# A change to a kernel

A Trainium2 kernel in raw Bass. Each change is traced through the code before it is run; then its result is given, and at the end why.

## The inputs

From the reference program:

~~~python
kernel_name = 'mk_xattn_ffn_d2_seqx_r4_8f97bb'
~~~

The reference program's inputs, by name, type and shape:

~~~text
x: float32 [32, 128, 256]
ctx_1024: float32 [32, 128, 256]
itok_BxS2_0_31: int32 [32, 128]
mask_BxS2_ff1: float32 [32, 128]
L0_xattn_Wq: float32 [256, 256]
L0_xattn_bq: float32 [256]
L0_xattn_Wk: float32 [256, 256]
L0_xattn_bk: float32 [256]
L0_xattn_Wv: float32 [256, 256]
L0_xattn_bv: float32 [256]
L0_xattn_Wo: float32 [256, 256]
L0_xattn_bo: float32 [256]
L0_ffn_router_w: float32 [8, 256]
L0_ffn_w1: float32 [8, 1024, 256]
L0_ffn_w2: float32 [8, 256, 1024]
L0_ffn_expert_scale: float32 [8]
L1_xattn_Wq_c: float32 [256, 256]
L1_xattn_bq_c: float32 [256]
L1_xattn_Wk_s: float32 [256, 256]
L1_xattn_bk_s: float32 [256]
L1_xattn_Wv_s: float32 [256, 256]
L1_xattn_bv_s: float32 [256]
L1_xattn_Wq_s: float32 [256, 256]
L1_xattn_bq_s: float32 [256]
L1_xattn_Wk_c: float32 [256, 256]
L1_xattn_bk_c: float32 [256]
L1_xattn_Wv_c: float32 [256, 256]
L1_xattn_bv_c: float32 [256]
L1_xattn_Wg: float32 [256, 512]
L1_xattn_bg: float32 [256]
L1_ffn_Wg: float32 [256, 8]
L1_ffn_bg: float32 [8]
L1_ffn_W1: float32 [8, 256, 1024]
L1_ffn_W2: float32 [8, 256, 1024]
L1_ffn_W3: float32 [8, 1024, 256]
~~~

## The kernel

This version passes the check below. Parts that the changes do not touch are left out, as marked.

~~~python
from contextlib import ExitStack
import concourse.bass as bass
import concourse.mybir as mybir
ALU = mybir.AluOpType
ACT = mybir.ActivationFunctionType
AX = mybir.AxisListType
F32, F16, I32, U32 = mybir.dt.float32, mybir.dt.float16, mybir.dt.int32, mybir.dt.uint32
P = 128
NB = 32
D = 256
DC = D // P
HEADS, HD = 16, 16
# ... lines 13 to 35 left out
def build(nc, a, out):
    with ExitStack() as ctx:
# ... lines 38 to 79 left out
        psum = ctx.enter_context(nc.psum_tensor("psum", [P, 8, 512], F32))
# ... lines 81 to 109 left out
        def due(v):
            return not isinstance(v, int) or v > 0
# ... lines 112 to 186 left out
        def first_attention():
# ... lines 188 to 260 left out
            lg_done, top_steps, top_done, hot_steps, hot_ready = (psem(n) for n in ("lg_done", "top_steps", "top_done", "hot_steps", "hot_ready"))
            cnt_done, cnt_read, slot_steps, slot_ready, slots_kept = (psem(n) for n in (
                "cnt_done", "cnt_read", "slot_steps", "slot_ready", "slots_kept"))
# ... lines 264 to 273 left out
            def inside(b):
                return 0 <= b < NB
            def last_of(b):
                if not inside(b):
                    return None
                g, j, n = group_of[b]
                return g if j == n - 1 else None
            def weights_of(b):
                if b == NB - 1:
                    return SINGLE
                return last_of(b) if b < NB - RG else None
# ... lines 285 to 485 left out
            def a_act(act):
# ... lines 487 to 525 left out
                        if b == 0:
                            act.wait_ge(kv_const, 48)
                        if due(b - 1):
                            act.wait_ge(st_done[NR - 1], b - 1)
                        for c in range(DC):
                            i = act.activation(kT[:, b % 2, c, :], psum[:, 1, c * P:(c + 1) * P], ACT.Identity, bias=bk[:, c:c + 1])
                        i.then_inc(k_ready, 1)
                def v_out(b):
                    if inside(b):
                        if due(b - 2):
                            act.wait_ge(u_done, b - 2)
                        act.activation(v32[:, b % 3, :, 0:HD], psum[:, 1, 256:512].rearrange("p (h d) -> p h d", h=HEADS), ACT.Copy).then_inc(v_ready, 1)
                def mT_out(b):
                    if inside(b):
                        act.wait_ge(mt_done, b + 1)
                        act.activation(mT[:, :], psum[:, SB, 0:P // 2].bitcast(F16), ACT.Copy).then_inc(mT_ready, 1)
                def cexp(b):
                    if inside(b):
                        act.wait_ge(m_ready, b + 1)
                        if due(b - 1):
                            act.wait_ge(att_ready, b - 1)
                        m = mexp[:, :].rearrange("p (r x) -> p r x", r=NR)[:, :, 0:HB].rearrange("p r (c e) -> p r c e", c=DC)
                        act.activation(cneg[:, b % 2, :].rearrange("p (c r e) -> p r c e", c=DC, r=NR), m, ACT.Exp, scale=-1.0,
                                       bias=negrow[:, b % 3, 0:1]).then_inc(c_ready, 1)
                def expo(b, r):
                    if inside(b):
                        act.wait_ge(st_done[r], b + 1)
                        if b == 0:
                            act.wait_ge(col_ready, 1)
                        if due(b):
                            for j in range(4):
                                act.wait_ge(pv_done[j], b)
                        act.activation(pT[:, r, :, :].rearrange("p j q -> p (j q)"), psum[:, SB + r, :], ACT.Exp,
                                       bias=amc[:, b:b + 1]).then_inc(exp_done[r], 1)
                def pvT_out(b):
                    if inside(b):
                        for j in range(4):
                            act.wait_ge(pv_done[j], b + 1)
                        if due(b):
                            act.wait_ge(back_done, b)
                        act.activation(oT[:, :, :].rearrange("p t q -> p (t q)"), psum[:, 7, :], ACT.Copy).then_inc(pvT_ready, 1)
                def oT_out(b):
                    if inside(b):
                        act.wait_ge(ot_done, b + 1)
                        if due(b):
                            act.wait_ge(out_done, b)
                        act.activation(attT[:, :, :].rearrange("p c t -> p (c t)"), psum[:, 7, 0:D], ACT.Copy).then_inc(oT_ready, 1)
                def high(b):
                    if inside(b):
                        act.wait_ge(stage_ld[b % 2], nth(b))
                        act.activation(piece(arena, b, 0), stage[:, b % 2, :], ACT.Copy, scale=W_SCALE).then_inc(stage_hi, 1)
                def normalise_x1(b):
                    if inside(b):
                        p = b % 2
                        act.wait_ge(n2_rstd, 3 * b + 3)
                        act.wait_ge(x1_ready, b + 1)
                        if due(b - 1):
                            act.wait_ge(xs_st[p], nth(b - 2))
                            act.wait_ge(x2t_done, b - 1)
                        act.activation(xn2[:, p, :], xnew[:, p, :], ACT.Identity, bias=rstd2[:, p, 1:2],
                                       scale=rstd2[:, p, 0:1]).then_inc(xn2_ready, 1)
                def x2T_out(b):
                    if inside(b):
                        act.wait_ge(x2t_done, b + 1)
                        if due(b):
                            act.wait_ge(lg_done, b)
                        act.activation(xn2T[:, :, :].rearrange("p c t -> p (c t)"), psum[:, 1, 0:D], ACT.Copy).then_inc(x2T_ready, 1)
                def expert_exp(g):
                    n = WGROUPS[g][1]
                    act.wait_ge(d8_ready, g + 1 if g < SINGLE else len(GROUPS))
                    if due(g):
                        act.wait_ge(prob_ready, g)
                    act.activation(ge8[:, 0:n, :], gd8[:, 0:n, :], ACT.Exp).then_inc(e8_ready, 1)
                def second_exp(g):
                    n = WGROUPS[g][1]
                    act.wait_ge(prob_ready, g + 1)
                    if due(g):
                        act.wait_ge(w_ready, g)
                    act.activation(gsec[:, 0:n], gz[:, 2, 0:n], ACT.Exp).then_inc(sec_ready, 1)
                for b in range(-3, NB + 7):
                    k_out(b + 1)
                    v_out(b + 1)
                    q_out(b + 1)
                    pvT_out(b - 1)
                    x2T_out(b - 3)
                    high(b)
                    xnT_out(b + 2)
                    mT_out(b)
                    cexp(b)
                    expo(b, 0)
                    expo(b, 1)
                    expo(b, 2)
                    expo(b, 3)
                    oT_out(b - 1)
                    normalise_x(b + 3)
                    normalise_x1(b - 2)
                    if b in (NB, NB + 2):
                        turn_act(act, b - NB)
                        turn_act(act, b - NB + 1)
                    if weights_of(b - 3) is not None:
                        expert_exp(weights_of(b - 3))
                    if weights_of(b - 4) is not None:
                        second_exp(weights_of(b - 4))
            def a_pe(pe):
                pe.wait_ge(ident_ready, 1)
                pe.wait_ge(rowf_ready, 1)
                pe.wait_ge(row_ld, 32)
                for k in range(2):
                    i = pe.transpose(psum[:, 2, k * NB:(k + 1) * NB], rows_f[:, k, :], ident[0:NB, 0:NB])
                i.then_inc(rowt_done, 1)
                def penalty(b, r, n):
                    seg = slice(b % RB * P, (b % RB + 1) * P)
                    first, second = (code[32 * r:32 * r + n, (b // RB) % 2, i, seg] for i in range(2))
                    pe.matmul(psum[:, SB + r, :].rearrange("p (j k) -> p j k", j=HB), first, rows(second, HB), start=True, stop=False)
                def scores(b):
                    if inside(b):
                        p = b % 2
                        pe.wait_ge(q_ready, b + 1)
                        pe.wait_ge(k_ready, b + 1)
                        pe.wait_ge(code_ld[(b // RB) % 2], 16 * NR * (b // (2 * RB) + 1))
                        for r in range(NR):
                            if due(b):
                                pe.wait_ge(exp_done[r], b)
                            penalty(b, r, NC)
                        for c in range(DC):
                            for e in range(2):
                                for r in range(NR):
                                    g = slice(32 * r, 32 * r + 32)
                                    j = 2 * c + e
                                    i = pe.matmul(psum[:, SB + r, j * P:(j + 1) * P], qeo[g, p, c, e, :], kT[g, p, c, :],
                                                  start=False, stop=(j == HB - 1))
                                    if j == HB - 1:
                                        i.then_inc(s_done[r], 1)
                def transpose_m(b):
                    if inside(b):
                        pe.wait_ge(m_ready, b + 1)
                        pe.transpose(psum[:, SB, 0:P // 2].bitcast(F16), mexp[:, :], ident16[:, :]).then_inc(mt_done, 1)
                def scores_t(b):
                    if inside(b):
                        p = b % 2
                        if b == 0:
                            pe.wait_ge(sel_ready, 1)
                        for r in (1, 2, 3, 0):
                            if r == 0:
                                pe.wait_ge(mT_ready, b + 1)
                            penalty(b, r, NC - 1)
                        for j in range(HB):
                            for r in range(NR):
                                g = slice(32 * r, 32 * r + 32)
                                pe.matmul(psum[:, SB + r, j * P:(j + 1) * P], msel[g, j, :], mT[g, :], start=False, stop=False)
                        for c in range(DC):
                            for r in range(NR):
                                g = slice(32 * r, 32 * r + 32)
                                i = pe.matmul(psum[:, SB + r, 2 * c * P:(2 * c + 2) * P], kT[g, p, c, :],
                                              qeo[g, p, c, :, :].rearrange("p e q -> p (e q)"), start=False, stop=(c == DC - 1))
                                if c == DC - 1:
                                    i.then_inc(st_done[r], 1)
                def values(b):
                    if inside(b):
                        for r in range(NR):
                            pe.wait_ge(exp_done[r], b + 1)
                        pe.wait_ge(v_ready, b + 1)
                        for h in range(HEADS):
                            c, r, e, t, j = h // 8, (h % 8) // 2, h % 2, h // 4, h % 4
                            i = pe.matmul(psum[32 * j:32 * j + 32, 7, t * P:(t + 1) * P], v32[:, b % 3, h, :], pT[:, r, 2 * c + e, :],
                                          start=True, stop=True)
                            if t == 3:
                                i.then_inc(pv_done[j], 1)
                def transpose_back(b):
                    if inside(b):
                        pe.wait_ge(pvT_ready, b + 1)
                        for t in range(4):
                            i = pe.transpose(psum[:, 7, t * P:(t + 1) * P], oT[:, t, :], ident[:, :])
                        i.then_inc(back_done, 1)
                def unseen(b):
                    if inside(b):
                        if b == 0:
                            pe.wait_ge(made, 2)
                            pe.wait_ge(bo_ready, 1)
                        pe.wait_ge(mask_ready, b + 1)
                        if due(b):
                            pe.wait_ge(x1_ready, b)
                        pe.matmul(psum[:, 2, 0:HEADS * (HD + 1)].rearrange("p (h d) -> p h d", h=HEADS), other[:, b % 3, :], v32[:, b % 3, :, 0:HD + 1],
                                  start=True, stop=True).then_inc(u_done, 1)
                def transpose_x(b):
                    if inside(b):
                        pe.wait_ge(xn_ready, b + 1)
                        if due(b):
                            pe.wait_ge(q_ready, b)
                        for c in range(DC):
                            i = pe.transpose(psum[:, 0, c * P:(c + 1) * P], xn[:, c * P:(c + 1) * P], ident[:, :])
                        i.then_inc(xt_done, 1)
                def project_q(b):
                    if inside(b):
                        pe.wait_ge(xnT_ready, b + 1)
                        if b == 0:
                            pe.wait_ge(q_const, 32)
                        for o in range(DC):
                            for c in range(DC):
# ... lines 725 to 731 stand in the diff
                            pe.wait_ge(kv_const, 48)
                        if due(b):
                            pe.wait_ge(k_ready, b)
# ... lines 735 to 747 stand in the diff
                def transpose_o(b):
                    if inside(b):
                        pe.wait_ge(att_ready, b + 1)
                        for c in range(DC):
                            i = pe.transpose(psum[:, 7, c * P:(c + 1) * P], att[:, c * P:(c + 1) * P], ident[:, :])
                        i.then_inc(ot_done, 1)
                def project_o(b):
                    if inside(b):
                        pe.wait_ge(oT_ready, b + 1)
                        for c in range(DC):
                            i = pe.matmul(psum[:, 2, 0:D], attT[:, c, :], wo[:, c, :], start=(c == 0), stop=(c == DC - 1))
                        i.then_inc(out_done, 1)
                def transpose_x1(b):
                    if inside(b):
                        pe.wait_ge(xn2_ready, b + 1)
                        if b + 5 <= NB:
                            pe.wait_ge(k_ready, b + 5)
                            pe.wait_ge(v_ready, b + 5)
                        else:
                            pe.wait_ge(top_done, b)
                            if last_of(b - 2) is not None and count_bank(last_of(b - 2)) == 1:
                                pe.wait_ge(cnt_read, last_of(b - 2) + 1)
                        for c in range(DC):
                            i = pe.transpose(psum[:, 1, c * P:(c + 1) * P], xn2[:, b % 2, c * P:(c + 1) * P], ident[:, :])
                        i.then_inc(x2t_done, 1)
                def logits(b):
                    if inside(b):
                        pe.wait_ge(x2T_ready, b + 1)
                        if due(b):
                            pe.wait_ge(top_done, b)
                        for c in range(DC):
                            i = pe.matmul(psum[:, 1, 256:256 + E], xn2T[:, c, :], wr[:, c, :], start=(c == 0), stop=(c == DC - 1))
                        i.then_inc(lg_done, 1)
                def count(g, b):
                    n, bank = GROUPS[g][1], count_bank(g)
                    at, to, _ = place(g)
                    if bank == 0:
                        pe.wait_ge(q_ready, NB)
                    elif inside(b):
                        pe.wait_ge(x2T_ready, b + 1)
                    pe.wait_ge(hot_ready, g + 1)
                    if due(g):
                        pe.wait_ge(cnt_read, g)
                    cum, tot = 264, 264 + RG * E
                    pe.matmul(psum[:, bank, cum:cum + n * E], tri16[:, :], ghots16[:, at:to, :].rearrange("p j e -> p (j e)"), start=True, stop=(n == 1))
                    for j in range(n - 1):
                        o = psum[:, 1, cum + (j + 1) * E:cum + n * E].rearrange("p (j e) -> p j e", e=E)
                        pe.matmul(o, ones16[:, :], rows(ghots16[:, j, :], n - 1 - j), start=False, stop=(j == n - 2))
                    for j in range(n):
                        i = pe.matmul(psum[:, bank, tot:tot + E], ones16[:, :], ghots16[:, at + j, :], start=(j == 0), stop=(j == n - 1))
                    i.then_inc(cnt_done, 1)
                def values_bias():
                    pe.wait_ge(a_const, 96)
                    pe.wait_ge(col_ready, 1)
                    for c in range(DC):
                        i = pe.matmul(psum[:, 2, 0:D], bvc[:, c:c + 1].to_broadcast([P, P]), wo[:, c, :], start=(c == 0), stop=(c == DC - 1))
                    i.then_inc(bo_done, 1)
                for b in range(-3, NB + 6):
                    scores(b)
                    values(b - 1)
                    transpose_x1(b - 3)
                    unseen(b - 1)
                    transpose_x(b + 2)
                    transpose_back(b - 1)
                    if last_of(b - 4) is not None:
                        count(last_of(b - 4), b - 3)
                    logits(b - 3)
                    if b == NB:
                        turn_pe(pe, 0)
                        turn_pe(pe, 1)
# ... lines 818 to 825 stand in the diff
                    project_q(b + 2)
                    project_o(b - 1)
            def a_dve(dve, tables):
                dve.wait_ge(ident_ready, 1)
                by_row = ident[:, :].rearrange("p (r x) -> p r x", r=NR)
                dve.tensor_reduce(even[:, :], by_row[:, :, 0:HD], AX.XY, ALU.add)
                dve.tensor_reduce(pick[:, :], by_row[:, :, 0:HB].rearrange("p r j -> p j r"), AX.X, ALU.add).then_inc(sel_steps, 1)
                dve.wait_ge(sel_steps, 1)
                dve.tensor_scalar(qscale[:, 0:1], even[:, :], HD ** -0.5, None, ALU.mult)
                dve.tensor_scalar(qscale[:, 1:2], even[:, :], -(HD ** -0.5), HD ** -0.5, ALU.mult, ALU.add)
                dve.tensor_scalar(msel[:, :, :], cols(pick[:, :], P), -1.0, None, ALU.mult).then_inc(sel_ready, 1)
                def stats1(b):
                    if inside(b):
                        dve.wait_ge(x_ld[b % 4], 16 * (b // 4 + 1))
                        if due(b - 1):
                            dve.wait_ge(n1_rstd, 3 * (b - 1))
                        if due(b):
                            dve.wait_ge(n1_stat, b)
                        dve.bn_stats(st1[:, :], x8[:, b % 8, :]).then_inc(n1_steps, 1)
                        dve.wait_ge(n1_steps, b + 1)
                        dve.bn_aggr(mv1[:, b % 2, :], st1[:, :]).then_inc(n1_stat, 1)
                def residual(b):
                    if inside(b):
                        p = b % 2
                        dve.wait_ge(out_done, b + 1)
                        dve.wait_ge(res_ready, b + 1)
                        if due(b - 1):
                            dve.wait_ge(x1_st[p], nth(b - 2))
                            dve.wait_ge(xn2_ready, b - 1)
                        dve.tensor_tensor(xnew[:, p, :], psum[:, 2, 0:D], x8[:, b % 8, :], ALU.add).then_inc(x1_ready, 1)
                        dve.wait_ge(x1_ready, b + 1)
                        if due(b):
                            dve.wait_ge(n2_stat, b)
                        dve.bn_stats(st2[:, :], xnew[:, p, :]).then_inc(n2_steps, 1)
                        dve.wait_ge(n2_steps, b + 1)
                        dve.bn_aggr(mv2[:, p, :], st2[:, :]).then_inc(n2_stat, 1)
                def count_unseen(b):
                    if inside(b):
                        dve.wait_ge(mask_ready, b + 1)
                        if due(b):
                            dve.wait_ge(neg_ready, b)
                        dve.tensor_reduce(nother[:, :], other[:, b % 3, :], AX.X, ALU.add).then_inc(neg_steps, 1)
                        dve.wait_ge(neg_steps, 2 * b + 1)
                        dve.tensor_scalar(nother[:, :], nother[:, :], 1e30, -1e30, ALU.mult, ALU.add).then_inc(neg_steps, 1)
                        dve.wait_ge(neg_steps, 2 * b + 2)
                        dve.tensor_scalar(negrow[:, b % 3, :], nother[:, :], NEG, None, ALU.min).then_inc(neg_ready, 1)
                def maxima(b):
                    if inside(b):
                        if due(b):
                            dve.wait_ge(m_ready, b)
                        for r in range(NR):
                            dve.wait_ge(s_done[r], b + 1)
                            i = dve.tensor_reduce(mx[:, r, :], psum[:, SB + r, :].rearrange("p (j k) -> p j k", j=HB), AX.X, ALU.max)
                        i.then_inc(max_steps, 1)
                        dve.wait_ge(max_steps, b + 1)
                        dve.wait_ge(neg_ready, b + 1)
                        if due(b):
                            dve.wait_ge(c_ready, b)
                            dve.wait_ge(mt_done, b)
                        dve.tensor_scalar(mexp[:, :].rearrange("p (r x) -> p r x", r=NR)[:, :, 0:HB], mx[:, :, :],
                                          negrow[:, b % 3, 0:1], None, ALU.max).then_inc(m_ready, 1)
                def combine(b):
                    if inside(b):
                        dve.wait_ge(c_ready, b + 1)
                        dve.wait_ge(u_done, b + 1)
                        dve.wait_ge(back_done, b + 1)
                        if due(b):
                            dve.wait_ge(ot_done, b)
                        n = HEADS * (HD + 1)
                        dve.tensor_tensor(n17[:, :, :], psum[:, 2, 0:n].rearrange("p (h d) -> p h d", h=HEADS),
                                          cols(cneg[:, b % 2, :], HD + 1), ALU.mult).then_inc(comb_steps, 1)
                        dve.wait_ge(comb_steps, 3 * b + 1)
                        dve.tensor_tensor(n17[:, :, :], n17[:, :, :], psum[:, 7, :].rearrange("p (h d) -> p h d", h=HEADS)[:, :, 0:HD + 1], ALU.add).then_inc(comb_steps, 1)
                        dve.wait_ge(comb_steps, 3 * b + 2)
                        dve.reciprocal(rden[:, :], n17[:, :, HD:HD + 1].rearrange("p h a -> p (h a)")).then_inc(comb_steps, 1)
                        dve.wait_ge(comb_steps, 3 * b + 3)
                        dve.tensor_tensor(att[:, :].rearrange("p (h d) -> p h d", h=HEADS), n17[:, :, 0:HD],
                                          cols(rden[:, :], HD), ALU.mult).then_inc(att_ready, 1)
                def low(b):
                    if inside(b):
# ... lines 906 to 908 left out
                def top(b):
                    if inside(b):
# ... lines 911 to 921 left out
                        dve.max_index(gidx[:, at + j, :], gtop[:, at + j, :], psum[:, 1, 256:256 + E]).then_inc(top_done, 1)
                def hots(g):
                    first, n = GROUPS[g]
                    at, to, older = place(g)
                    dve.wait_ge(top_done, first + n)
# ... lines 927 to 939 left out
                def slots_out(g):
# ... lines 941 to 944 left out
                    if due(g):
                        dve.wait_ge(slots_kept, g)
                        dve.wait_ge(cnt_read, g)
# ... lines 948 to 950 left out
                    dve.tensor_tensor(carry[:, :], psum[:, bank, tot:tot + E], carry[:, :], ALU.add).then_inc(cnt_read, 1)
# ... lines 952 to 1020 left out
                for b in range(-3, NB + 7):
                    residual(b - 2)
                    maxima(b)
                    if last_of(b - 4) is not None and b > NB:
                        slots_out(last_of(b - 4))
                        if last_of(b - 4) == len(GROUPS) - 1:
                            tables(dve)
                    top(b - 3)
                    if last_of(b - 4) is not None and b < NB:
                        slots_out(last_of(b - 4))
                    combine(b - 1)
                    if last_of(b - 4) is not None and b == NB:
                        slots_out(last_of(b - 4))
                    if weights_of(b - 5) is not None and weights_of(b - 5) < SINGLE:
                        weights_out(weights_of(b - 5))
                    if last_of(b - 3) is not None:
                        hots(last_of(b - 3))
# ... lines 1038 to 1040 left out
                    if weights_of(b - 4) is not None:
# ... lines 1042 to 1056 left out
        def first_experts():
# ... lines 1058 to 1088 left out
            def inside(j):
                return 0 <= j < N_B
# ... lines 1091 to 1120 left out
            def tables(dve):
# ... lines 1122 to 1127 left out
                for s in (1, 2, 4):
# ... lines 1129 to 1131 left out
                    src, dst = dst, (bend2 if dst is bend else bend)
                assert src is bend
# ... lines 1134 to 1283 left out
                def transpose_x(j):
                    if inside(j):
                        p = j % NT
                        if j == 0:
                            sp.wait_ge(xhi_ready, 1)
                            sp.dma_start_transpose(xT[:, 0, 0, :, :], x16[:, 0, 0, :]).then_inc(xT_high, 16)
                            sp.wait_ge(xlo_ready, 1)
                            sp.dma_start_transpose(xT[:, 0, 1, :, :], x16[:, 0, 1, :]).then_inc(xT_ld[0], 16)
                            return
                        sp.wait_ge(xlo_ready, j + 1)
                        if due(j - NT + 1):
                            sp.wait_ge(up_done, 2 * (j - NT + 1))
                        sp.dma_start_transpose(xT[:, p, :, :, :].rearrange("p h c t -> p (h c) t"),
                                               x16[:, p, :, :].rearrange("p h d -> p (h d)")).then_inc(xT_ld[p], 16)
# ... lines 1298 to 1324 left out
        def second_attention():
# ... lines 1326 to 1375 left out
            n2_steps, n2_stat, n2_rstd, xn2_ready, x2t_done, x2T_ready, lg_done, top_steps, top_done = (psem(f"c_{n}") for n in (
                "n2s", "n2stat", "n2rstd", "xn2", "x2t", "x2T", "lg", "tops", "top"))
            d_ready, ge_ready, hot_steps, hot_ready, cnt_done, cnt_read, slot_steps, slot_ready, w_steps, w_ready = (psem(f"c_{n}") for n in (
# ... lines 1379 to 1384 left out
            def inside(b):
                return 0 <= b < NB
            def last_of(b):
                if not inside(b):
                    return None
                g, j, n = group_of[b]
                return g if j == n - 1 else None
# ... lines 1392 to 1519 left out
            def c_act(act):
# ... lines 1521 to 1589 left out
                def x2T_out(b):
                    if inside(b):
                        act.wait_ge(x2t_done, b + 1)
                        if due(b):
                            act.wait_ge(lg_done, b)
                        act.activation(xn2T[:, :, :].rearrange("p c t -> p (c t)"), psum[:, 3, D:2 * D], ACT.Copy).then_inc(x2T_ready, 1)
# ... lines 1596 to 1607 left out
                for b in range(NB + 3):
                    if last_of(b - 3) is not None:
                        second_exp(last_of(b - 3))
# ... lines 1611 to 1614 left out
                    x2T_out(b - 2)
# ... lines 1616 to 1620 left out
            def c_pe(pe):
# ... lines 1622 to 1630 left out
                def project_v(wt, src, bank):
                    for c in range(DC):
                        i = pe.matmul(psum[:, bank, 0:D + 1], src[:, c, :], wt[:, c, :], start=(c == 0), stop=(c == DC - 1))
                    return i
                def from_ctx(b):
                    if inside(b):
# ... lines 1637 to 1642 left out
                        project_v(wvs, ctxT[:, b % 2, :, :], 2).then_inc(vs_done, 1)
                def transpose_x(b):
                    if inside(b):
                        pe.wait_ge(xn_ready, b + 1)
                        if due(b):
                            pe.wait_ge(xnT_ready, b)
                        if due(b - 1):
                            pe.wait_ge(pT_ready, b - 1)
                        for c in range(DC):
                            i = pe.transpose(psum[:, 4, D + c * P:D + (c + 1) * P], xn[:, c * P:(c + 1) * P], ident[:, :])
                        i.then_inc(xt_done, 1)
# ... lines 1654 to 1726 left out
                def logits(b):
                    if inside(b):
                        pe.wait_ge(x2T_ready, b + 1)
                        if due(b):
                            pe.wait_ge(top_done, b)
                        if last_of(b - 1) is not None:
                            pe.wait_ge(cnt_read, last_of(b - 1) + 1)
# ... lines 1734 to 1736 left out
                def count(g):
                    n = GROUPS[g][1]
                    pe.wait_ge(hot_ready, g + 1)
                    if due(g):
                        pe.wait_ge(cnt_read, g)
# ... lines 1742 to 1756 left out
                for b in range(NB + 3):
                    scores(b)
                    if last_of(b - 3) is not None:
                        count(last_of(b - 3))
# ... lines 1761 to 1769 left out
            def c_dve(dve):
# ... lines 1771 to 1865 left out
                def top(b):
                    if inside(b):
# ... lines 1868 to 1876 left out
                        dve.max_index(gidx[:, j, :], gtop[:, j, :], lg[:, :]).then_inc(top_done, 1)
                def hots(g):
                    first, n = GROUPS[g]
                    dve.wait_ge(top_done, first + n)
# ... lines 1881 to 1905 left out
                def places(g):
# ... lines 1907 to 1909 left out
                    if due(g):
                        dve.wait_ge(cnt_read, g)
# ... lines 1912 to 1914 left out
                    dve.tensor_tensor(carry[:, :], psum[:, 7, tot:tot + E], carry[:, :], ALU.add).then_inc(cnt_read, 1)
# ... lines 1916 to 1939 left out
                for b in range(NB + 3):
                    softmax(b)
                    low_rows(b + 1)
                    g = last_of(b - 3)
                    add_experts(b + 2)
                    normalise(b)
                    if g is not None:
# ... lines 1947 to 1951 left out
                    if g is not None and last_of(b - 2) is not None:
                        slots_out(g)
                    top(b - 2)
                    if last_of(b - 2) is not None:
                        hots(last_of(b - 2))
                    elif g is not None:
# ... lines 1958 to 2056 left out
                def transpose_x(e, p, k):
                    pe.wait_ge(g_ld[p][k], 16 * (e // 2 + 1))
                    if e > 0:
                        pe.wait_ge(xlo, CBLK * e + k)
                    for c in range(DC):
                        i = pe.transpose(turned(e, k)[:, c * P:(c + 1) * P], xg[:, p, k, c * P:(c + 1) * P], ident[:, :])
                    i.then_inc(tx_done, 1)
# ... lines 2064 to 2334 left out
~~~

## The check

Each version is built for the chip and then run in the instruction-level simulator with its race detector on. The run must end, and the outputs must be finite and agree with the reference within bounds. A version can fail by a data race, a semaphore race, a deadlock, NaN or inf, wrong values, a read of memory that it has not written, or a refusal by the build. The simulator fills memory that was never written with NaN and refuses most reads of bytes that still belong to an earlier tile.

## Change 1, to the kernel above

~~~diff
--- before.py
+++ after.py
@@ -725,7 +725,7 @@
                                 i = pe.matmul(psum[:, 0, o * P:(o + 1) * P], wq[:, c, o * P:(o + 1) * P], xnT[:, c, :],
                                               start=(c == 0), stop=(c == DC - 1))
                         i.then_inc(q_done, 1)
-                def project_kv(b):
+                def project_k(b):
                     if inside(b):
                         pe.wait_ge(ctx_ld[b % 2], nth(b))
                         if b == 0:
@@ -735,13 +735,16 @@
                             pe.wait_ge(v_ready, b)
                         if due(b - 4):
                             pe.wait_ge(x2T_ready, b - 4)
-                            pe.wait_ge(top_done, b - 4)
-                        if last_of(b - 6) is not None:
-                            pe.wait_ge(cnt_read, last_of(b - 6) + 1)
                         for o in range(DC):
                             for c in range(DC):
                                 pe.matmul(psum[:, 1, o * P:(o + 1) * P], wk[:, c, o * P:(o + 1) * P], ctxT[:, b % 2, c, :],
                                           start=(c == 0), stop=(c == DC - 1))
+                def project_v(b):
+                    if inside(b):
+                        if due(b - 4):
+                            pe.wait_ge(top_done, b - 4)
+                        if last_of(b - 6) is not None:
+                            pe.wait_ge(cnt_read, last_of(b - 6) + 1)
                         for c in range(DC):
                             i = pe.matmul(psum[:, 1, 256:512], ctxT[:, b % 2, c, :], wv[:, c, :], start=(c == 0), stop=(c == DC - 1))
                         i.then_inc(kv_done, 1)
@@ -818,8 +821,9 @@
                     if b in (NB + 1, NB + 2):
                         turn_pe(pe, b - NB + 1)
                     transpose_m(b)
+                    project_k(b + 2)
                     scores_t(b)
-                    project_kv(b + 2)
+                    project_v(b + 2)
                     transpose_o(b - 1)
                     if b == -2:
                         values_bias()
~~~

### Trace

1. Hunks in order.
 - Hunk 1: `project_kv` is renamed `project_k`.
 - Hunk 2: `project_k` keeps the waits on `ctx_ld`, `kv_const`, `k_ready`, `v_ready` and `x2T_ready`, and writes `psum[:, 1, 0:256]`. `project_v` takes the waits on `top_done` and `cnt_read`, writes `psum[:, 1, 256:512]` and increments `kv_done`.
 - Hunk 3: `project_k(b + 2)` goes ahead of `scores_t(b)`, and `project_v(b + 2)` takes the old place of `project_kv(b + 2)`.

2. Users of bank 1. TensorE writes K to 0:256, V to 256:512, the `transpose_x1` result to 0:256, logits to 256:256+E, and some counts from column 264. ScalarE reads it in `k_out`, `v_out` and `x2T_out`. VectorE reads it in `top`, for example `dve.max_index(gidx[:, at + j, :], gtop[:, at + j, :], psum[:, 1, 256:256 + E])`, and in `slots_out` when the count lies there.

3. Does the early K write destroy data that is still needed? At b = 3, `project_k(5)` waits `k_ready` >= 5 and `v_ready` >= 5, so blocks 0 to 4 have been copied out. It also waits `x2T_ready` >= 1, so `x2T_out(0)` has read columns 0:256. Logits of block 0 lie from column 256, which K does not write. By bytes nothing is lost.

4. Do the accumulation bits break? The K matmul with `start=True` clears the bits of the whole bank, as the Trainium skill's PSUM page says. `logits(b - 3)` and `count` were issued earlier on TensorE, whose matmuls complete in program order, so their groups are closed. `project_v` opens its own group with `start=(c == 0)`. `scores_t` between the two writes banks SB+r only. This closes.

5. Can it deadlock? At b = 3 `project_k(5)` needs `k_out(4)` and `v_out(4)`, which open ScalarE's trip 3, and `x2T_out(0)`, in the same trip before `mT_out(3)`. None needs `scores_t(3)`. At b = -2, `project_k(0)` has no `due` waits. At b = 29, `project_k(31)` needs `x2T_ready` >= 27, from `x2T_out(26)` in ScalarE's trip 29. From b = 30 both halves are skipped by `inside`. `kv_done` still rises once per block, after both halves. No cycle appears.

6. The removed waits: what now orders `project_k(5)` against `top(0)`? The former sequence waited `top_done` >= 1 before any K matmul; that wait now stands only in `project_v(5)`. TensorE's preceding item in trip 3 is `transpose_m(3)`, which waits `m_ready` >= 4. VectorE runs `residual(1)`, `maxima(3)`, `top(0)`, so `m_ready` reaches 4 before `top(0)` begins and says nothing of its end.

7. Do the other waits of `project_k(5)` imply that `top(0)` is over? `k_ready`, `v_ready` and `x2T_ready` are ScalarE increments. `logits(0)` waits on `top_done` only if `due(0)`, and 0 is not due; at a middle trip b = 10, `logits(7)` waits `top_done` >= 7, which covers `top(6)` and not `top(7)`. The copies `k_out(11)` and `v_out(11)` depend on earlier projections and older attention steps. No printed edge covers `top(b - 3)`.

8. Do the two overlap in time? `maxima(3)` releases `transpose_m(3)`; TensorE then issues four 128-column K matmuls into bank 1, all 128 partitions. VectorE, directly after `maxima(3)`, starts `top(0)` on bank 1, with `logits(0)` already queued before `transpose_m(3)`. The windows meet by construction, at b = 3 and at each trip to b = 29.

9. Does it matter that the columns differ (0:256 against 256:256+E)? The Trainium skill's PSUM page states that a TensorE write and a VectorE read of one bank and quadrant at once collide even at disjoint columns, and that the hardware does not arbitrate. K covers every quadrant, and the logits are read across the token partitions.

10. The `cnt_read` wait moved too. When `last_of(b - 4)` is a group, `slots_out` reads its bank-1 counts after `top(b - 3)` on VectorE; `project_k(b + 2)` can now write that bank meanwhile. It is the same fault a second time.

11. Forecast: bytes, accumulation bits and progress hold. The unguarded pair is the K matmul against the VectorE reads in `top`, from b = 3, in one bank, with no ordering on any schedule. A PSUM bank conflict is expected first; the remaining chance is that the detector compares byte ranges only.

Verdict before the run: it fails with a data race (chance of passing: 10 in 100).

### Result

The version failed with a data race.

~~~text
PsumBankConflict: PSUM bank conflict (core 0): PE WRITE(psum) and the earlier DVE READ(psum) both use PSUM bank 1, partitions 0-31, and nothing orders them: the earlier instruction is DVE instruction #92 and engine PE is only synchronized with DVE instructions through #90.
Prior Instruction I-34066 : DVE MaxIndex wait:S[top_steps]>=1 out=[dt.uint32@gidx_136_set:[[32, 128], [1, 8]]] in=[dt.float32@gtop_135_set:[[32, 128], [1, 8]], dt.float32@psum_set+768:[[4096, 128], [1, 8]]]  update:S[top_done]++1
Current Instruction I-10100 :  PE Matmult wait:S[x2T_ready]>=1 out=[dt.float32@psum_set+512:[[4096, 128], [1, 128]]] in=[dt.float32@ctxT_60_set+256:[[512, 128], [1, 128]], dt.float32@wk_95_set:[[512, 128], [1, 128]]] start_tensor_calc=True stop_tensor_calc=False tile_size=(128, 128) tile_position=(0, 0) 
~~~

## Trying a fix

Steps 6 to 9 found this, and step 10 its twin. DVE #92 is the `max_index` in `top`, reading at psum+768; the Matmult at psum+512 is `project_k`'s, synchronized only through #90. Both removed waits must precede K's first write.

~~~diff
--- before.py
+++ after.py
@@ -736,4 +736,7 @@
                         if due(b - 4):
                             pe.wait_ge(x2T_ready, b - 4)
+                            pe.wait_ge(top_done, b - 4)
+                        if last_of(b - 6) is not None:
+                            pe.wait_ge(cnt_read, last_of(b - 6) + 1)
                         for o in range(DC):
                             for c in range(DC):
@@ -742,8 +745,4 @@
                 def project_v(b):
                     if inside(b):
-                        if due(b - 4):
-                            pe.wait_ge(top_done, b - 4)
-                        if last_of(b - 6) is not None:
-                            pe.wait_ge(cnt_read, last_of(b - 6) + 1)
                         for c in range(DC):
                             i = pe.matmul(psum[:, 1, 256:512], ctxT[:, b % 2, c, :], wv[:, c, :], start=(c == 0), stop=(c == DC - 1))
~~~

K now follows `top(b - 3)` and any `slots_out` of the trip, and V follows K on TensorE, so bank 1 is free for both. The new risk is a deadlock, since `scores_t(b)` now stands behind these waits. VectorE runs `top` and `slots_out` before `combine(b - 1)`, and `count` and `logits` are issued earlier. Only the left-out source of `slots_kept` could close a cycle, which is unlikely for an older group. Chance of passing: 93 in 100.

The patched version passed the check.

The run confirms that the two waits ahead of K close the reported conflict without a deadlock; the patched version was not run on a chip. Neither wait was tested alone. K stays ahead of `scores_t`, but it waits for `top`, and for `slots_out` up to its increment of `cnt_read`, and `scores_t` queues behind both waits. "Only the left-out source of `slots_kept`" is too narrow: left-out lines of `top` and `slots_out` could wait too.

## Why change 1 failed

The rule is the Trainium skill's PSUM page: a TensorE write and a VectorE read of one bank and quadrant at once collide, disjoint columns included. Before the change, one pair of waits on `top_done` and `cnt_read` stood ahead of all the matmuls of `project_kv`, K's included. A chip would be harmed where the accesses overlap in time: it raises `PSUM_COLLISION` and the read mostly returns wrong data.

The trace in hindsight. The forecast was right. Steps 6, 7 and 9 decided it, and they hold. Step 8's "The windows meet by construction" concerns timing; the message shows only that nothing orders the pair. Step 11's doubt whether the detector compares byte ranges only is settled: it works by bank and partitions. The second fault in step 10, the `cnt_read` wait, was not reported. It rests partly on left-out lines (`GROUPS`, `count_bank`, part of `slots_out`). The patched version has `cnt_read` ahead of the K matmuls again, so K waits for those reads too.

To carry over. When the matmuls into one PSUM bank are split in two, check that each half is ordered, by its own waits or through earlier instructions, against every other engine's reads and writes of that bank in the quadrants it writes, whichever columns they use. A wait left with the later half does not protect the earlier one.
